# Sharing the look-ahead scan of the next image's magnitude between VectorE and ScalarE, with its own hand-off semaphores

A Trainium2 kernel in raw Bass, reviewed for correctness before it was run.

## The reference

~~~python
import numpy as np
import jax
import jax.numpy as jnp
def _softmax(x, axis=-1):
    return jax.nn.softmax(x, axis=axis)
def _gelu(x):
    return jax.nn.gelu(x, approximate=True)
def _silu(x):
    return jax.nn.silu(x)
def _sigmoid(x):
    return jax.nn.sigmoid(x)
def _layernorm(x, axis=-1, eps=1e-5):
    m = jnp.mean(x, axis=axis, keepdims=True)
    v = jnp.var(x, axis=axis, keepdims=True)
    return (x - m) / jnp.sqrt(v + eps)
def _scatter_add(tgt, idx, src, axis=0):
    return tgt.at[idx].add(src)
def _segment_sum(src, seg, n):
    return jax.ops.segment_sum(src, seg, n)
kernel_name = 'mk_conv_seq_d1_conv_nchw512_70007c'
def setup_inputs(seed: int = 0):
    np.random.seed(seed)
    _w = jnp.asarray
    def _rec_inputs():
        import jax
        import jax.numpy as jnp
        _gk = jax.random.key(seed)
        x = -9.26e-05 + 0.9999 * jax.random.normal(jax.random.fold_in(_gk, 1), (8, 512, 96, 96), jnp.float32)
        return x
    x = _rec_inputs()
    def _L0_conv_setup():
        import jax, jax.numpy as jnp
        import numpy as np
        key = jax.random.key(seed)
        ks = jax.random.split(key, 4)
        B, C, H, W = (8, 512, 96, 96)
        Cq = C // 8
        s = 1.0 / np.sqrt(C)
        return {'x': jax.random.normal(ks[0], (B, C, H, W), jnp.float32), 'Wq': jax.random.normal(ks[1], (Cq, C), jnp.float32) * s, 'bq': jnp.zeros((Cq,), jnp.float32), 'Wk': jax.random.normal(ks[2], (Cq, C), jnp.float32) * s, 'bk': jnp.zeros((Cq,), jnp.float32), 'Wv': jax.random.normal(ks[3], (C, C), jnp.float32) * s, 'bv': jnp.zeros((C,), jnp.float32), 'gamma': jnp.full((1,), 0.1, jnp.float32)}
    _L0_conv_all = _L0_conv_setup()
    _L0_conv_in = {k: v for k, v in _L0_conv_all.items() if k in ('Wq', 'bq', 'Wk', 'bk', 'Wv', 'bv', 'gamma', )}
    del _L0_conv_all
    return {
        "x": x,
        "L0_conv_Wq": _L0_conv_in["Wq"],
        "L0_conv_bq": _L0_conv_in["bq"],
        "L0_conv_Wk": _L0_conv_in["Wk"],
        "L0_conv_bk": _L0_conv_in["bk"],
        "L0_conv_Wv": _L0_conv_in["Wv"],
        "L0_conv_bv": _L0_conv_in["bv"],
        "L0_conv_gamma": _L0_conv_in["gamma"],
    }
def reference(x, L0_conv_Wq, L0_conv_bq, L0_conv_Wk, L0_conv_bk, L0_conv_Wv, L0_conv_bv, L0_conv_gamma):
    import jax
    import jax.numpy as jnp
    def _L0_conv_ref(x, Wq, bq, Wk, bk, Wv, bv, gamma):
        import jax, jax.numpy as jnp
        import numpy as np
        B, C, H, W = x.shape
        q = jnp.einsum('bchw,oc->bohw', x, Wq) + bq[None, :, None, None]
        k = jnp.einsum('bchw,oc->bohw', x, Wk) + bk[None, :, None, None]
        v = jnp.einsum('bchw,oc->bohw', x, Wv) + bv[None, :, None, None]
        eH = jnp.einsum('bchw,bcpw->bhwp', q, k)
        diag = jnp.eye(H, dtype=bool)[None, :, None, :]
        eH = jnp.where(diag, -jnp.inf, eH)
        eW = jnp.einsum('bchw,bchp->bhwp', q, k)
        att = jax.nn.softmax(jnp.concatenate([eH, eW], axis=3), axis=3)
        attH, attW = (att[..., :H], att[..., H:])
        outH = jnp.einsum('bcpw,bhwp->bchw', v, attH)
        outW = jnp.einsum('bchp,bhwp->bchw', v, attW)
        return gamma.reshape(()) * (outH + outW) + x
    def _gn(v, G=32, eps=1e-5):
        B_, C_, H_, W_ = v.shape
        g = v.reshape(B_, G, C_ // G, H_, W_)
        m = jnp.mean(g, axis=(2, 3, 4), keepdims=True)
        s = jnp.var(g, axis=(2, 3, 4), keepdims=True)
        return ((g - m) / jnp.sqrt(s + eps)).reshape(v.shape)
    def _ln_c(v, eps=1e-6):
        m = jnp.mean(v, axis=1, keepdims=True)
        s = jnp.var(v, axis=1, keepdims=True)
        return (v - m) / jnp.sqrt(s + eps)
    def _ln_t(v, eps=1e-5):
        m = jnp.mean(v, axis=-1, keepdims=True)
        s = jnp.var(v, axis=-1, keepdims=True)
        return (v - m) / jnp.sqrt(s + eps)
    def _to_tokens(v):
        B_, C_, H_, W_ = v.shape
        return v.reshape(B_, C_, H_ * W_).transpose(0, 2, 1)
    def _from_tokens(t, like):
        B_, C_, H_, W_ = like.shape
        return t.transpose(0, 2, 1).reshape(B_, C_, H_, W_)
    x = _L0_conv_ref(x, L0_conv_Wq, L0_conv_bq, L0_conv_Wk, L0_conv_bk, L0_conv_Wv, L0_conv_bv, L0_conv_gamma)
    return x
_drawn_inputs = setup_inputs
def setup_inputs(seed=0):
    import zlib
    import numpy as np
    out = dict(_drawn_inputs(seed))
    spreads = {'L0_conv_bq': (0.0, 0.377), 'L0_conv_bk': (0.0, 0.8), 'L0_conv_bv': (0.0, 0.8)}
    factors = {}
    for name, (base, spread) in spreads.items():
        noise = np.random.default_rng([zlib.crc32(name.encode()), seed]).standard_normal(out[name].shape)
        drawn = base * np.exp(spread * noise) if base else spread * noise
        out[name] = jnp.asarray(drawn.astype(out[name].dtype))
    for name, factor in factors.items():
        out[name] = (out[name] * factor).astype(out[name].dtype)
    return out
~~~

## The kernel before

This version passed the check below.

Parts that the change does not touch are left out, as marked.

~~~python
from contextlib import ExitStack
import concourse.bass as bass
from concourse import mybir
F32 = mybir.dt.float32
F16 = mybir.dt.float16
BF16 = mybir.dt.bfloat16
I32 = mybir.dt.int32
ALU = mybir.AluOpType
ACT = mybir.ActivationFunctionType
AX_X = mybir.AxisListType.X
RMAX = bass.bass_isa.ReduceOp.max
P = 128
EXPONENT = 0x7F800000
TOP = 2.0 ** 14
TINY = 2.0 ** -40
MASKED = -1e38
ROW, COL = 0, 1
def criss_cross_attention(nc, x, wqkT, wvT, bqk, bv, gamma, out):
    B, C, H, W = x.shape
    L = H
    assert H == W and C % P == 0 and L <= P
    HW = H * W
    CT = C // P
    CQ = wqkT.shape[1] // 2
    assert 2 * CQ == P
    BLK = 256
    PT = BLK // P
    NB = HW // BLK
    assert BLK % P == 0 and NB % 2 == 0
    SUBS = PT + 1
    ITEMS = NB * SUBS
    G = 4
    NG = L // G
    NP = NG // 2
    PAIRS = 2 * NP
    TT = 2
    TP = CT // TT
    HALF = 2 * NG * TT
    GROUPS = TP * HALF
    VU = 6
    LOADS = GROUPS // TT
    assert LOADS % VU == 0 and CT % TT == 0
    CH = 2 * G * W
    NCH = HW // CH
    SCW = 1536
    SCAN = HW * CT // SCW
    NXT = 2
    AHEAD = 2
    OUTS = 3
    V_OUT = 3
    QK_PIECES = 8
    HEAD = 20
    STATS = 6
    TURN = 10
    S_ITEMS = HEAD + NP + STATS
    T_ITEMS = ITEMS - S_ITEMS
    DEAL = (T_ITEMS - TURN) // 2
    assert T_ITEMS == 2 * DEAL + TURN
    RES_LAG = 2
    STORE_LAG = 14
    PROLOGUE_LAG = 4
    PROLOGUE_SCAN = 4 + 3 * (SCAN - 1) + PROLOGUE_LAG
# ... lines 63 to 67 left out
    vT = nc.dram_tensor("v_pixel_major", [B, HW, CT * 2 * P], F16, kind="Internal").ap()
# ... lines 69 to 72 left out
    qk = nc.dram_tensor("qk_halves", [B, 2, P, HW], F16, kind="Internal").ap()
# ... lines 74 to 91 left out
    k_lo, _ = place("k_lo", [P, HW], F16, at=acc1_at)
    x_next = [place(f"x_next{s}", [P, SCW], F32, at=acc1_at + 2 * HW + s * SCW * 4)[0] for s in range(NXT)]
    at = acc1_at + 2 * HW + NXT * SCW * 4
    njoint, _ = place("njoint", [L, L], F32, at=at)
    shift, _ = place("shift", [L, 2, L], F32, at=at + L * 4)
    scaled, _ = place("scaled", [L, 2, L], F32, at=at + 3 * L * 4)
    factor_rowT, _ = place("factor_rowT", [L, L], F32, at=at + 5 * L * 4)
    assert 2 * HW + NXT * SCW * 4 + 6 * L * 4 <= 4 * HW
    prob_row, prob_row_at = place("prob_row", [L, L, L], F32)
    prob_col, prob_col_at = place("prob_col", [L, L, L], F32)
# ... lines 102 to 107 left out
    FIRST = 6
    x_first = [place(f"x_first{k}", [P, SCW], F32, at=prob_col_at + k * SCW * 4)[0] for k in range(FIRST)]
    assert FIRST * SCW * 4 <= L * L * 4 and SCAN % FIRST == 0 and SCAN % NXT == 0
    wqk_hi, _ = place("wqk_hi", [P, CT, P], F16)
    wqk_lo, _ = place("wqk_lo", [P, CT, P], F16)
# ... lines 113 to 134 left out
    wmax, _ = place("wmax", [P, 3], F32)
    xmax_blk, _ = place("xmax_blk", [P, SCAN], F32)
    xmax_own, _ = place("xmax_own", [P, 1], F32)
    xmax, _ = place("xmax", [P, 1], F32)
# ... lines 139 to 144 left out
    S_FACTOR, O_FACTOR, SCALE_QK, SCALE_V, SCALE_X, BIAS_QK, EVAC_QK, EVAC_V = range(8)
    scales_next, _ = place("scales_next", [P, 8], F32)
    proj, _ = place("proj", [P, 8], F32)
    att_next, _ = place("att_next", [P, 2], F32)
    att, _ = place("att", [P, 2], F32)
    assert base[0] <= nc.sbuf_usable_end
    with ExitStack() as ctx:
        pair = [ctx.enter_context(nc.psum_tensor(f"banks{2 * k}{2 * k + 1}", [P, 2, 512], F32)) for k in range(4)]
        bank = [pair[k // 2][:, k % 2, :] for k in range(8)]
        def sem(name):
            return ctx.enter_context(nc.semaphore(name))
        weights_loaded = sem("weights_loaded")
        ident_zero = sem("ident_zero")
        consts_set = sem("consts_set")
        const_chain = sem("const_chain")
        wmax_own_ready = sem("wmax_own_ready")
        wmax_ready = sem("wmax_ready")
        w_scale_chain = sem("w_scale_chain")
        w_hi_ready = sem("w_hi_ready")
        weights_split = sem("weights_split")
        waits_carried = sem("waits_carried")
        x_first_loaded = [sem(f"x_first_loaded{k}") for k in range(FIRST)]
        x_first_seen = sem("x_first_seen")
        x_next_loaded = [sem(f"x_next_loaded{s}") for s in range(NXT)]
        x_next_seen = sem("x_next_seen")
        xmax_own_ready = sem("xmax_own_ready")
        xmax_ready = sem("xmax_ready")
        scale_chain = sem("scale_chain")
        att_saved = sem("att_saved")
        proj_ready = sem("proj_ready")
        att_ready = sem("att_ready")
        x_loaded = [sem(f"x_loaded{s}") for s in range(2)]
        x_hi_ready = sem("x_hi_ready")
        x_split = sem("x_split")
        v_mm = sem("v_mm")
        v_hi_ready = sem("v_hi_ready")
        v_ready = sem("v_ready")
        v_stored = [sem(f"v_stored{k}") for k in range(V_OUT)]
        qk_mm = sem("qk_mm")
        qk_evac = sem("qk_evac")
        qk_hi_ready = sem("qk_hi_ready")
        qk_ready = sem("qk_ready")
        qk_stored = [sem(f"qk_stored{s}") for s in range(2)]
        qk_loaded = [sem(f"qk_loaded{c}") for c in range(2)]
        s_ready = sem("s_ready")
        nmax_raw = sem("nmax_raw")
        nmax_ready = sem("nmax_ready")
        s_shifted = sem("s_shifted")
# ... lines 193 to 213 left out
        CHAIN = 7
        LINKS = 5
        ROUNDS = {"v": NB * PT // V_OUT, "x": NB // 2, "load": LOADS // VU}
# ... lines 217 to 219 left out
        T_BANK = 6
# ... lines 221 to 228 left out
        def wait_alone(eng, semaphore, value):
            eng.wait_ge(semaphore, value)
            eng.sem_inc(waits_carried, 1)
        def group_at(i):
            return i // HALF, (COL, ROW)[i // (NG * TT) % 2], i // TT % NG, i % TT
# ... lines 234 to 239 left out
        def pair_at(p):
            return (ROW, p) if p < NP else (COL, p - NP)
        def scan_at_pair(p):
            return range(p * SCAN // PAIRS, (p + 1) * SCAN // PAIRS)
        def groups_after(k, items):
            if not items:
                return range(k, k + 1)
            if k < DEAL:
                return range(k * HALF // DEAL, (k + 1) * HALF // DEAL)
            k -= DEAL + TURN
            return range(HALF + k * HALF // DEAL, HALF + (k + 1) * HALF // DEAL) if k >= 0 else range(0)
        block = ctx.enter_context(nc.Block())
        @block.sync
        def _(sp):
            for k in range(V_OUT):
                sp.sem_inc(v_stored[k], 16)
            for s in range(2):
                sp.sem_inc(qk_stored[s], 16)
            for tt in range(TT):
                for c in range(NCH):
                    sp.sem_inc(out_stored[tt][c], 16)
            sp.dma_start(wqk_raw[:, :, :], wqkT.rearrange("(t c) o -> c t o", c=P)).then_inc(weights_loaded, 16)
            sp.dma_start(wv_raw[:, :, :], wvT.rearrange("(t c) o -> c t o", c=P)).then_inc(weights_loaded, 16)
            sp.dma_start(bqk_col[:, :], bqk.rearrange("(c u) -> c u", u=1)).then_inc(weights_loaded, 16)
            with nc.allow_non_contiguous_dma(reason="a few columns of constants"):
                sp.dma_start(bv_col[:, :], bv.rearrange("(t c) -> c t", c=P)).then_inc(weights_loaded, 16)
                sp.dma_start(gamma_col[:, :], gamma.rearrange("(a u) -> a u", u=1).broadcast_to([P, 1])).then_inc(
                    weights_loaded, 16
                )
            def load_next(batch, scan, c):
                sp.wait_ge(x_next_seen, scan * SCAN + c + 1)
                for w in range(0, SCW, SCW // 2):
                    sp.dma_start(
                        x_next[c % NXT][:, w:w + SCW // 2], x_scan[batch, :, c * SCW + w:c * SCW + w + SCW // 2]
                    ).then_inc(x_next_loaded[c % NXT], 16)
            def load_qk(b):
                for s in range(2):
                    wait_alone(sp, qk_stored[s], (b + 1) * (ROUNDS["x"] * 16) + 16)
                for tt in range(TT):
                    for c in range(NCH):
                        wait_alone(sp, out_stored[tt][c], b * (TP * 16) + 16)
                for piece in range(QK_PIECES):
                    c = piece * 2 // QK_PIECES
                    px = slice(piece * HW // QK_PIECES, (piece + 1) * HW // QK_PIECES)
                    sp.dma_start(q_both[0:CQ, px], qk[b, 0, 0:CQ, px]).then_inc(qk_loaded[c], 16)
                    sp.dma_start(q_both[CQ:P, px], qk[b, 1, 0:CQ, px]).then_inc(qk_loaded[c], 16)
                    sp.dma_start(k_hi[0:CQ, px], qk[b, 0, CQ:P, px]).then_inc(qk_loaded[c], 16)
                    sp.dma_start(k_hi[CQ:P, px], qk[b, 0, CQ:P, px]).then_inc(qk_loaded[c], 16)
                    sp.dma_start(k_lo[0:CQ, px], qk[b, 1, CQ:P, px]).then_inc(qk_loaded[c], 16)
                    sp.dma_start(k_lo[CQ:P, px], qk[b, 1, CQ:P, px]).then_inc(qk_loaded[c], 16)
            def load_v(b, n):
                tp, o, h, _ = group_at(n * TT)
                u = n % VU
                if n >= VU:
                    sp.wait_ge(o_mm, b * GROUPS + (n - VU + 1) * TT + ONE0)
                sp.dma_start(
                    v_in[u][:, :, :, :, :].rearrange("p s y a c -> p s (y a c)"),
                    vT_load[o][b, tp, :, h * G:(h + 1) * G, :],
                ).then_inc(v_loaded[u], 16)
            def store_chunk(b, g):
                tp, o, h, tt = group_at(g)
                px = slice(h // 2 * CH, (h // 2 + 1) * CH)
                sp.wait_ge(res_added[tt][h // 2], b * (TP * 16) + tp * 16 + 16)
                sp.dma_start(out_acc[b, tp * TT + tt, :, px], acc[tt][:, px]).then_inc(out_stored[tt][h // 2], 16)
            def batch(b, items):
                load_qk(b)
                if items:
                    for c in range(NXT):
                        load_next((b + 2) % B, b + 1, c)
                for t in range(V_OUT):
                    wait_alone(sp, v_stored[t], (b + 1) * (ROUNDS["v"] * 16) + 16)
                wait_alone(sp, o_mm, b * GROUPS + ONE0)
                for n in range(VU):
                    load_v(b, n)
                for p in range(PAIRS):
                    if items:
                        for c in scan_at_pair(p):
                            if c + NXT < SCAN:
                                load_next((b + 2) % B, b + 1, c + NXT)
                for g in range(GROUPS):
                    tp, o, h, tt = group_at(g)
                    if tt and g // TT + VU < LOADS:
                        load_v(b, g // TT + VU)
                    if g % HALF >= STORE_LAG:
                        tp, o, h, tt = group_at(g - STORE_LAG)
                        if o == ROW and h % 2:
                            store_chunk(b, g - STORE_LAG)
                    if g % HALF == HALF - 1:
                        for last in range(g - STORE_LAG + 1, g + 1):
                            if group_at(last)[2] % 2:
                                store_chunk(b, last)
            with sp.Fori(0, SCAN // FIRST) as i:
                for k in range(FIRST):
                    sp.wait_ge(x_first_seen, i * FIRST + k + 1)
                    sp.dma_start(
                        x_first[k][:, :], x_scan[0, :, bass.ds((i * FIRST + k) * SCW, SCW)]
                    ).then_inc(x_first_loaded[k], 16)
            for c in range(SCAN):
                load_next(1, 0, c)
            with sp.Fori(0, B - 1) as b:
                batch(b, True)
            batch(B - 1, False)
            for tt in range(TT):
                for c in range(NCH):
                    sp.wait_ge(out_stored[tt][c], B * (TP * 16) + 16)
        @block.gpsimd
        def _(pool):
            pool.sem_inc(qk_ready, QK_READY0)
            nc.gpsimd.memset(ident[:, :], 0.0).then_inc(ident_zero, 1)
            nc.gpsimd.memset(diag_bf[:, :, :], 0.0).then_inc(ident_zero, 1)
# ... lines 350 to 363 left out
            pool.wait_ge(wmax_ready, 1)
            def reduce_xmax(scan):
                wait_alone(pool, xmax_own_ready, scan + 1)
                nc.gpsimd.partition_all_reduce(xmax[:, :], xmax_own[:, :], P, RMAX).then_inc(xmax_ready, 1)
                wait_alone(pool, xmax_ready, scan + 1)
            def low_qk(m, n):
                pool.wait_ge(qk_hi_ready, m * NB + n + 1)
# ... lines 371 to 373 left out
            def item(m, i):
                n, sub = divmod(i, SUBS)
                if sub == 0 and n > 0:
                    low_qk(m, n - 1)
                if sub == PT and n == NB - 1:
                    low_qk(m, n)
            def normalise(b, j):
# ... lines 381 to 396 left out
            def batch(b, items):
                LA = AHEAD + 2
# ... lines 399 to 412 left out
                for k in range(T_ITEMS if items else GROUPS):
# ... lines 414 to 416 left out
                            reduce_xmax(b + 2)
                    for g in groups_after(k, items):
                        tp, o, h, tt = group_at(g)
                        if tp == 0 and tt == 0 and g // TT + LA < 2 * NG:
                            normalise(b, g // TT + LA)
                        if g % HALF >= RES_LAG:
                            tp, o, h, tt = group_at(g - RES_LAG)
                            if o == ROW and h % 2:
                                add_residual(b, g - RES_LAG)
                        if g % HALF == HALF - 1:
                            for last in range(g - RES_LAG + 1, g + 1):
                                add_residual(b, last)
            reduce_xmax(0)
            for i in range(ITEMS):
                item(0, i)
                if i == PROLOGUE_SCAN + 2:
                    reduce_xmax(1)
            with pool.Fori(0, B - 1) as b:
                batch(b, True)
            batch(B - 1, False)
        @block.scalar
        def _(act):
            act.sem_inc(e_ready, E0)
            act.sem_inc(col_act, ONE0)
            act.wait_ge(w_scale_chain, 4)
            nc.scalar.activation(wqk_hi[:, :, :], wqk_raw[:, :, :], ACT.Copy, scale=w_scale[:, 0:1]).then_inc(
                w_hi_ready, 1
            )
            nc.scalar.activation(wv_hi[:, :, :], wv_raw[:, :, :], ACT.Copy, scale=w_scale[:, 1:2]).then_inc(
                w_hi_ready, 1
            )
            def load_block(m, n):
                act.wait_ge(x_split, m * NB + n - 2 + SPLIT0 + 1)
                act.dma_start(x_raw[n % 2][:, :, :], x_blk[m % B, :, :, n * BLK:(n + 1) * BLK]).then_inc(
                    x_loaded[n % 2], 16
                )
            def store_v(m, n, j):
                tile = n * PT + j
                k = tile % V_OUT
                act.wait_ge(v_ready, m * (NB * PT) + tile + 1 + V_READY0)
                act.dma_start(
                    vT[m, n * BLK + j * P:n * BLK + (j + 1) * P, :],
                    v_out[k][:, :, :, :].rearrange("p t a c -> p (t a c)"),
                ).then_inc(v_stored[k], 16)
            def store_qk(m, n):
                act.wait_ge(qk_ready, m * NB + n + 1 + QK_READY0)
                px = slice(n * BLK, (n + 1) * BLK)
                act.dma_start(qk_store[m, :, :, px], qk_pair[n % 2][:, :, :]).then_inc(qk_stored[n % 2], 16)
            def split_hi(m, n):
                if n == 0:
                    wait_alone(act, proj_ready, m + 1)
                act.wait_ge(x_loaded[n % 2], m * (ROUNDS["x"] * 16) + (n // 2 + 1) * 16)
                act.wait_ge(qk_mm, m * NB + n - 2 + QK_MM0 + 1)
                nc.scalar.activation(
                    x_hi[n % 2][:, :, :], x_raw[n % 2][:, :, :], ACT.Copy, scale=proj[:, SCALE_X:SCALE_X + 1]
                ).then_inc(x_hi_ready, 1)
            def high_v(m, n, j):
                tile = n * PT + j
                k = tile % V_OUT
                act.wait_ge(v_mm, m * (NB * PT) + tile + 1)
                act.wait_ge(v_stored[k], m * (ROUNDS["v"] * 16) + (tile // V_OUT) * 16 + 16)
                nc.scalar.activation(
                    v_out[k][:, :, 0, :], bank[tile % 2][:, :].rearrange("p (t c) -> p t c", t=CT), ACT.Copy,
                    scale=proj[:, EVAC_V:EVAC_V + 1],
                ).then_inc(v_hi_ready, 1)
            def high_qk(m, n):
                act.wait_ge(qk_evac, m * NB + n + 1 + ONE0)
                act.wait_ge(qk_stored[n % 2], m * (ROUNDS["x"] * 16) + (n // 2) * 16 + 16)
                nc.scalar.copy(qk_pair[n % 2][:, 0, :], qk_f32[:, :]).then_inc(qk_hi_ready, 1)
            def item(m, i):
                n, sub = divmod(i, SUBS)
                if sub == 0:
                    if n > 0:
                        high_qk(m, n - 1)
                    if n + 1 < NB:
                        split_hi(m, n + 1)
                if sub < PT:
                    high_v(m, n, sub)
                if sub > 0:
                    store_v(m, n, sub - 1)
                if sub == 1 and n > 0:
                    store_qk(m, n - 1)
                if i == 1:
                    load_block(m, 2)
                if sub == PT:
                    if n + 3 < NB:
                        load_block(m, n + 3)
                    elif n + 3 - NB < 2:
                        load_block(m + 1, n + 3 - NB)
# ... lines 506 to 508 left out
            def exp_pair(b, p):
                o, q = pair_at(p)
                n = b * PAIRS + p
                act.wait_ge(nmax_ready, n + 1)
                for g in range(G):
                    strip = slice((q * 2 + 1) * G + g, (q * 2 + 1) * G + g + 1)
# ... lines 515 to 518 left out
                    )
                act.wait_ge(s_shifted, n + 1)
                strips = slice(q * 2 * G, q * 2 * G + G)
                nc.scalar.activation(prob[o][:, strips, :], prob[o][:, strips, :], ACT.Exp).then_inc(e_ready, 1)
            def high_parts(b, j):
                o, h = strips_at(j)
                act.wait_ge(pT_ready, b * (2 * NG) + j + 1)
                nc.scalar.activation(
                    parts[o][:, h * G:(h + 1) * G, 0, :], strip_bank[T_BANK + j % 2][:, :, :], ACT.Copy, scale=TOP
                ).then_inc(p_hi_ready, 1)
            def evacuate_column(b, g):
                tp, o, h, tt = group_at(g)
                if h == 0 and tp == 0:
                    wait_alone(act, s_ready, (b + 1) * PAIRS)
                if h == 0 and tp > 0:
                    for c in range(NCH):
                        wait_alone(act, out_stored[tt][c], b * (TP * 16) + tp * 16 + 16)
                act.wait_ge(o_mm, b * GROUPS + g + 1 + ONE0)
                nc.scalar.activation(
                    acc_strips[tt][COL][:, h * G:(h + 1) * G, :], out_bank[g % OUTS], ACT.Identity,
                    scale=att[:, O_FACTOR:O_FACTOR + 1], bias=gbv_col[:, tp * TT + tt:tp * TT + tt + 1],
                ).then_inc(col_act, 1)
            def batch(b, items):
                wait_alone(act, att_ready, b + 1)
                for k in range(HEAD):
                    if items:
                        item(b + 1, k)
                for p in range(PAIRS):
                    if items and p < NP:
                        item(b + 1, HEAD + p)
                    exp_pair(b, p)
                for k in range(STATS):
                    if k == 2:
                        act.wait_ge(shift_ready, b + 1)
                        nc.scalar.activation(scaled[:, :, :], shift[:, :, :], ACT.Exp).then_inc(shift_exp, 1)
                    if items:
                        item(b + 1, HEAD + NP + k)
                for j in range(AHEAD):
                    high_parts(b, j)
                for k in range(T_ITEMS if items else GROUPS):
                    if items:
                        item(b + 1, S_ITEMS + k)
                    for g in groups_after(k, items):
                        tp, o, h, tt = group_at(g)
                        if tp == 0 and tt == 0 and g // TT + AHEAD < 2 * NG:
                            high_parts(b, g // TT + AHEAD)
                        if o == COL and tt == 0:
                            evacuate_column(b, g)
                if items:
                    split_hi(b + 2, 0)
            for n in range(2):
                load_block(0, n)
            split_hi(0, 0)
            for i in range(ITEMS):
                item(0, i)
            split_hi(1, 0)
            with act.Fori(0, B - 1) as b:
                batch(b, True)
            batch(B - 1, False)
        @block.vector
        def _(dve):
            dve.sem_inc(x_first_seen, FIRST)
            dve.sem_inc(x_next_seen, NXT)
            dve.sem_inc(v_ready, V_READY0)
            dve.sem_inc(qk_evac, ONE0)
            dve.sem_inc(x_split, SPLIT0)
            dve.sem_inc(row_added, ONE0)
            dve.sem_inc(col_dve, ONE0)
            dve.sem_inc(p_ready, P0)
            dve.wait_ge(weights_loaded, 5 * 16)
            nc.vector.tensor_scalar(gbv_col[:, :], bv_col[:, :], gamma_col[:, 0:1], None, ALU.mult).then_inc(
                const_chain, 1
            )
            for k, src in enumerate((wqk_raw[:, :, :], wv_raw[:, :, :])):
                nc.vector.tensor_reduce(
                    bound[:, k:k + 1], src, mybir.AxisListType.XY, ALU.max, apply_absolute_value=True
                ).then_inc(const_chain, 1)
            nc.vector.tensor_reduce(wmax_own[:, 2:3], bqk_col[:, :], AX_X, ALU.max, apply_absolute_value=True)
            dve.wait_ge(const_chain, 3)
            nc.vector.tensor_scalar(wmax_own[:, 0:2], bound[:, 0:2], float(C), None, ALU.mult).then_inc(
                wmax_own_ready, 1
            )
            def w_step(k, ins):
                ins.then_inc(w_scale_chain, 1)
                dve.wait_ge(w_scale_chain, k)
            dve.wait_ge(wmax_ready, 1)
# ... lines 605 to 618 left out
            ).then_inc(weights_split, 1)
            def make_scales(scan, has_earlier=True):
                def step(k, ins):
                    ins.then_inc(scale_chain, 1)
                    dve.wait_ge(scale_chain, scan * CHAIN + k)
                dve.wait_ge(xmax_ready, scan + 1)
                nc.vector.tensor_scalar(bound[:, 1:2], xmax[:, :], wmax[:, 1:2], TINY, ALU.mult, ALU.max)
                nc.vector.tensor_scalar(bound[:, 2:3], xmax[:, :], TINY, None, ALU.max)
# ... lines 627 to 678 left out
            def item(m, i):
                n, sub = divmod(i, SUBS)
                if sub == 1 and n + 1 < NB:
                    split_lo(m, n + 1)
                if sub < PT:
# ... lines 684 to 721 left out
            def evacuate_column(b, g):
                tp, o, h, tt = group_at(g)
                if h == 0 and tp == 0:
                    wait_alone(dve, s_ready, (b + 1) * PAIRS)
                    wait_alone(dve, factor_row_ready, b + 1)
                if h == 0 and tp > 0:
                    for c in range(NCH):
                        wait_alone(dve, out_stored[tt][c], b * (TP * 16) + tp * 16 + 16)
                dve.wait_ge(o_mm, b * GROUPS + g + 1 + ONE0)
                nc.vector.tensor_scalar(
                    acc_strips[tt][COL][:, h * G:(h + 1) * G, :], out_bank[g % OUTS], att[:, O_FACTOR:O_FACTOR + 1],
                    gbv_col[:, tp * TT + tt:tp * TT + tt + 1], ALU.mult, ALU.add,
                ).then_inc(col_dve, 1)
            def add_row(b, g):
                tp, o, h, tt = group_at(g)
                if h == 0 and tt == 0:
                    wait_alone(dve, col_act, b * (TP * NG) + (tp + 1) * NG + ONE0)
                if h == 0 and tt == 1:
                    wait_alone(dve, col_dve, b * (TP * NG) + (tp + 1) * NG + ONE0)
                dve.wait_ge(o_mm, b * GROUPS + g + 1 + ONE0)
                a = acc_strips[tt][ROW][:, h * G:(h + 1) * G, :]
                nc.vector.scalar_tensor_tensor(
                    out=a, in0=out_bank[g % OUTS], scalar=att[:, O_FACTOR:O_FACTOR + 1], in1=a,
                    op0=ALU.mult, op1=ALU.add,
                ).then_inc(row_added, 1)
            def see_next(scan, c):
                if c == 0:
                    wait_alone(dve, xmax_own_ready, scan + 1)
                dve.wait_ge(x_next_loaded[c % NXT], scan * (SCAN // NXT * 32) + (c // NXT + 1) * 32)
                nc.vector.tensor_reduce(
                    xmax_blk[:, c:c + 1], x_next[c % NXT][:, :], AX_X, ALU.max, apply_absolute_value=True
                ).then_inc(x_next_seen, 1)
            def see_all(scan):
                wait_alone(dve, x_next_seen, (scan + 1) * SCAN + NXT)
                nc.vector.tensor_reduce(xmax_own[:, :], xmax_blk[:, :], AX_X, ALU.max).then_inc(xmax_own_ready, 1)
            def joint(b):
                link = b * LINKS
                dve.wait_ge(stats_T, b + 1)
                row_nmax, row_esum = stat[0], stat[1]
                nc.vector.tensor_tensor(njoint[:, :], row_nmax, nmax[COL][:, :], ALU.min).then_inc(dve_chain, 1)
                dve.wait_ge(dve_chain, link + 1)
                nc.vector.tensor_tensor(shift[:, ROW, :], njoint[:, :], row_nmax, ALU.subtract)
                nc.vector.tensor_tensor(shift[:, COL, :], njoint[:, :], nmax[COL][:, :], ALU.subtract).then_inc(
                    shift_ready, 1
                )
            def factors(b):
                link = b * LINKS
                row_esum = stat[1]
                dve.wait_ge(shift_exp, b + 1)
                nc.vector.tensor_tensor(shift[:, ROW, :], scaled[:, ROW, :], row_esum, ALU.mult).then_inc(dve_chain, 1)
                nc.vector.tensor_tensor(shift[:, COL, :], scaled[:, COL, :], esum[COL][:, :], ALU.mult).then_inc(
                    dve_chain, 1
                )
                dve.wait_ge(dve_chain, link + 3)
                nc.vector.tensor_tensor(njoint[:, :], shift[:, ROW, :], shift[:, COL, :], ALU.add).then_inc(dve_chain, 1)
                dve.wait_ge(dve_chain, link + 4)
                nc.vector.reciprocal(shift[:, ROW, :], njoint[:, :]).then_inc(dve_chain, 1)
                dve.wait_ge(dve_chain, link + 5)
                nc.vector.tensor_tensor(factor_rowT[:, :], scaled[:, ROW, :], shift[:, ROW, :], ALU.mult)
                nc.vector.tensor_tensor(factor[COL][:, :], scaled[:, COL, :], shift[:, ROW, :], ALU.mult).then_inc(
                    factors_ready, 1
                )
            def factor_row(b):
                dve.wait_ge(factor_T, b + 1)
                nc.vector.tensor_copy(factor[ROW][:, :], stat[2]).then_inc(factor_row_ready, 1)
            def batch(b, items):
                wait_alone(dve, row_added, b * (GROUPS // 2) + ONE0)
                wait_alone(dve, col_act, b * (TP * NG) + ONE0)
                wait_alone(dve, proj_ready, b + 2)
                nc.vector.tensor_copy(att[:, :], att_next[:, :]).then_inc(att_ready, 1)
                dve.wait_ge(att_ready, b + 1)
                for k in range(HEAD):
                    if items:
                        item(b + 1, k)
                for p in range(PAIRS):
                    if items and p < NP:
                        item(b + 1, HEAD + p)
                    score_pair(b, p)
                    if items:
                        for c in scan_at_pair(p):
                            see_next(b + 1, c)
                for k in range(STATS):
                    if k == 0:
                        sum_even(b, PAIRS - 1)
                    if k == 1:
                        joint(b)
                    if k == 2:
                        factors(b)
                    if k == 3:
                        factor_row(b)
                        if items:
                            see_all(b + 1)
                    if items:
                        item(b + 1, HEAD + NP + k)
                for j in range(AHEAD):
                    low_parts(b, j)
                for k in range(T_ITEMS if items else GROUPS):
                    if items:
                        item(b + 1, S_ITEMS + k)
                        if k == 10:
                            make_scales(b + 2)
                    for g in groups_after(k, items):
                        tp, o, h, tt = group_at(g)
                        if tp == 0 and tt == 0 and g // TT + AHEAD < 2 * NG:
                            low_parts(b, g // TT + AHEAD)
                        if o == ROW:
                            add_row(b, g)
                        elif tt == 1:
                            evacuate_column(b, g)
                if items:
                    use_scales(b + 2)
                    split_lo(b + 2, 0)
            with dve.Fori(0, SCAN // FIRST) as i:
                for k in range(FIRST):
                    dve.wait_ge(x_first_loaded[k], i * 16 + 16)
                    nc.vector.tensor_reduce(
                        xmax_blk[:, bass.ds(i * FIRST + k, 1)], x_first[k][:, :], AX_X, ALU.max,
                        apply_absolute_value=True,
                    ).then_inc(x_first_seen, 1)
            dve.wait_ge(x_first_seen, SCAN + FIRST)
            nc.vector.tensor_reduce(xmax_own[:, :], xmax_blk[:, :], AX_X, ALU.max).then_inc(xmax_own_ready, 1)
            make_scales(0, False)
            use_scales(0, False)
            split_lo(0, 0)
            for i in range(ITEMS):
                item(0, i)
                c, late = divmod(i - 4 - PROLOGUE_LAG, 3)
                if late == 0 and 0 <= c < SCAN:
                    see_next(0, c)
                if i == PROLOGUE_SCAN + 1:
                    see_all(0)
                if i == ITEMS - 4:
                    make_scales(1)
            use_scales(1)
            split_lo(1, 0)
            with dve.Fori(0, B - 1) as b:
                batch(b, True)
            batch(B - 1, False)
        @block.tensor
        def _(pe):
            pe.sem_inc(qk_mm, QK_MM0)
            pe.sem_inc(o_mm, ONE0)
            pe.wait_ge(weights_split, 2)
            pe.wait_ge(consts_set, 3)
            def three_products(dst, stationary, moving):
                for t in range(CT):
                    (s_hi, s_lo), (m_hi, m_lo) = stationary(t), moving(t)
                    nc.tensor.matmul(dst, s_hi, m_hi, start=(t == 0), stop=False)
                    nc.tensor.matmul(dst, s_hi, m_lo, start=False, stop=False)
                    last = nc.tensor.matmul(dst, s_lo, m_hi, start=False, stop=(t == CT - 1))
                return last
            def item(m, i):
                n, sub = divmod(i, SUBS)
                s = n % 2
                if sub == 0:
# ... lines 877 to 918 left out
            def attend(b, i):
                tp, o, h, tt = group_at(i)
                if tp == 0 and tt == 0:
                    pe.wait_ge(p_ready, b * (2 * NG) + i // TT + 1 + P0)
                load = i // TT
# ... lines 924 to 941 left out
            def batch(b, items):
# ... lines 943 to 945 left out
                for p in range(PAIRS):
                    if items and p < NP:
                        item(b + 1, HEAD + p)
                    score_pair(b, p)
# ... lines 950 to 963 left out
                for k in range(T_ITEMS if items else GROUPS):
                    if items:
                        item(b + 1, S_ITEMS + k)
                    for g in groups_after(k, items):
                        tp, o, h, tt = group_at(g)
                        if tp == 0 and tt == 0 and g // TT + AHEAD < 2 * NG:
                            transpose_group(b, g // TT + AHEAD)
                        attend(b, g)
# ... lines 972 to 976 left out
def kernel(x, L0_conv_Wq, L0_conv_bq, L0_conv_Wk, L0_conv_bk, L0_conv_Wv, L0_conv_bv, L0_conv_gamma):
# ... lines 978 to 989 left out
    args = [
        nc.dram_tensor(n, a.shape, mybir.dt.from_np(a.dtype), kind="ExternalInput").ap() for n, a in arrays.items()
    ]
    out = nc.dram_tensor("out", arrays["x"].shape, F32, kind="ExternalOutput").ap()
# ... lines 994 to 996 left out
~~~

## The change

The scan of the next image that sets its fp16 scales ran entirely on VectorE. This version leaves the even chunks there and gives the odd chunks, always in slot `x_next[1]`, to ScalarE as an `ACT.Abs` pass whose accumulator output fills the chunk's column of `xmax_blk`. A chunk's sum of magnitudes is never below its maximum, so it can serve as the bound from which the scales are made. `x_next_seen` becomes one semaphore per slot, so each count is raised by one engine only.

~~~diff
--- before.py
+++ after.py
@@ -165,9 +165,9 @@
         waits_carried = sem("waits_carried")
         x_first_loaded = [sem(f"x_first_loaded{k}") for k in range(FIRST)]
         x_first_seen = sem("x_first_seen")
         x_next_loaded = [sem(f"x_next_loaded{s}") for s in range(NXT)]
-        x_next_seen = sem("x_next_seen")
+        x_next_seen = [sem(f"x_next_seen{s}") for s in range(NXT)]
         xmax_own_ready = sem("xmax_own_ready")
         xmax_ready = sem("xmax_ready")
         scale_chain = sem("scale_chain")
         att_saved = sem("att_saved")
@@ -266,9 +266,9 @@
                 sp.dma_start(gamma_col[:, :], gamma.rearrange("(a u) -> a u", u=1).broadcast_to([P, 1])).then_inc(
                     weights_loaded, 16
                 )
             def load_next(batch, scan, c):
-                sp.wait_ge(x_next_seen, scan * SCAN + c + 1)
+                sp.wait_ge(x_next_seen[c % NXT], scan * (SCAN // NXT) + c // NXT + 1)
                 for w in range(0, SCW, SCW // 2):
                     sp.dma_start(
                         x_next[c % NXT][:, w:w + SCW // 2], x_scan[batch, :, c * SCW + w:c * SCW + w + SCW // 2]
                     ).then_inc(x_next_loaded[c % NXT], 16)
@@ -436,8 +436,9 @@
             batch(B - 1, False)
         @block.scalar
         def _(act):
             act.sem_inc(e_ready, E0)
+            act.sem_inc(x_next_seen[1], 1)
             act.sem_inc(col_act, ONE0)
             act.wait_ge(w_scale_chain, 4)
             nc.scalar.activation(wqk_hi[:, :, :], wqk_raw[:, :, :], ACT.Copy, scale=w_scale[:, 0:1]).then_inc(
                 w_hi_ready, 1
@@ -478,8 +479,15 @@
                 nc.scalar.activation(
                     v_out[k][:, :, 0, :], bank[tile % 2][:, :].rearrange("p (t c) -> p t c", t=CT), ACT.Copy,
                     scale=proj[:, EVAC_V:EVAC_V + 1],
                 ).then_inc(v_hi_ready, 1)
+            def see_next(scan, c):
+                if c == 1:
+                    wait_alone(act, xmax_own_ready, scan + 1)
+                act.wait_ge(x_next_loaded[1], scan * (SCAN // NXT * 32) + (c // NXT + 1) * 32)
+                nc.scalar.activation(
+                    x_next[1][:, :], x_next[1][:, :], ACT.Abs, accum_out=xmax_blk[:, c:c + 1]
+                ).then_inc(x_next_seen[1], 1)
             def high_qk(m, n):
                 act.wait_ge(qk_evac, m * NB + n + 1 + ONE0)
                 act.wait_ge(qk_stored[n % 2], m * (ROUNDS["x"] * 16) + (n // 2) * 16 + 16)
                 nc.scalar.copy(qk_pair[n % 2][:, 0, :], qk_f32[:, :]).then_inc(qk_hi_ready, 1)
@@ -546,8 +554,12 @@
                 for p in range(PAIRS):
                     if items and p < NP:
                         item(b + 1, HEAD + p)
                     exp_pair(b, p)
+                    if items:
+                        for c in scan_at_pair(p):
+                            if c % 2 == 1:
+                                see_next(b + 1, c)
                 for k in range(STATS):
                     if k == 2:
                         act.wait_ge(shift_ready, b + 1)
                         nc.scalar.activation(scaled[:, :, :], shift[:, :, :], ACT.Exp).then_inc(shift_exp, 1)
@@ -570,16 +582,19 @@
                 load_block(0, n)
             split_hi(0, 0)
             for i in range(ITEMS):
                 item(0, i)
+                c, late = divmod(i - 4 - PROLOGUE_LAG, 3)
+                if late == 0 and 0 <= c < SCAN and c % 2 == 1:
+                    see_next(0, c)
             split_hi(1, 0)
             with act.Fori(0, B - 1) as b:
                 batch(b, True)
             batch(B - 1, False)
         @block.vector
         def _(dve):
             dve.sem_inc(x_first_seen, FIRST)
-            dve.sem_inc(x_next_seen, NXT)
+            dve.sem_inc(x_next_seen[0], 1)
             dve.sem_inc(v_ready, V_READY0)
             dve.sem_inc(qk_evac, ONE0)
             dve.sem_inc(x_split, SPLIT0)
             dve.sem_inc(row_added, ONE0)
@@ -749,11 +764,12 @@
                     wait_alone(dve, xmax_own_ready, scan + 1)
                 dve.wait_ge(x_next_loaded[c % NXT], scan * (SCAN // NXT * 32) + (c // NXT + 1) * 32)
                 nc.vector.tensor_reduce(
                     xmax_blk[:, c:c + 1], x_next[c % NXT][:, :], AX_X, ALU.max, apply_absolute_value=True
-                ).then_inc(x_next_seen, 1)
+                ).then_inc(x_next_seen[0], 1)
             def see_all(scan):
-                wait_alone(dve, x_next_seen, (scan + 1) * SCAN + NXT)
+                for s in range(NXT):
+                    wait_alone(dve, x_next_seen[s], (scan + 1) * (SCAN // NXT) + 1)
                 nc.vector.tensor_reduce(xmax_own[:, :], xmax_blk[:, :], AX_X, ALU.max).then_inc(xmax_own_ready, 1)
             def joint(b):
                 link = b * LINKS
                 dve.wait_ge(stats_T, b + 1)
@@ -798,9 +814,10 @@
                         item(b + 1, HEAD + p)
                     score_pair(b, p)
                     if items:
                         for c in scan_at_pair(p):
-                            see_next(b + 1, c)
+                            if c % 2 == 0:
+                                see_next(b + 1, c)
                 for k in range(STATS):
                     if k == 0:
                         sum_even(b, PAIRS - 1)
                     if k == 1:
@@ -845,9 +862,9 @@
             split_lo(0, 0)
             for i in range(ITEMS):
                 item(0, i)
                 c, late = divmod(i - 4 - PROLOGUE_LAG, 3)
-                if late == 0 and 0 <= c < SCAN:
+                if late == 0 and 0 <= c < SCAN and c % 2 == 0:
                     see_next(0, c)
                 if i == PROLOGUE_SCAN + 1:
                     see_all(0)
                 if i == ITEMS - 4:
~~~

## The check

The check is the build for the chip, then a run in the instruction-level simulator with its race detector on. The run must end, and the outputs must be finite and agree with the reference within bounds. The ways it can end:

A. it passes
B. a data race: two accesses to the same memory (SBUF, PSUM or DRAM) that nothing orders, a PSUM bank conflict among them
C. a semaphore race: a wait that different increments can meet, or an increment or clear that is not ordered with a wait and can change what the wait sees
D. deadlock or hang: instructions wait on each other for ever, whether the build finds the cycle, the simulator stops, or the run times out
E. NaN or inf turns up in an output or on the way
F. wrong values: finite, but they differ from the reference by more than the check allows
G. a read of memory that was never written or still holds another tile's data, or an access out of bounds
H. the build refuses the kernel: no space, an operand or instruction that the hardware rules do not allow, or a check of the builder such as low-precision accumulation
I. the chip stops the program with an error

## The review, before the run

**Counts on `x_next_seen`.** SCAN = 9216·4/1536 = 24, so each slot has 12 chunks per scan. Each semaphore starts at 1, by `dve.sem_inc(x_next_seen[0], 1)` and `act.sem_inc(x_next_seen[1], 1)`. SP waits for `scan * (SCAN // NXT) + c // NXT + 1`. Chunk 2 of scan 0 needs 2, reached after chunk 0; chunk 0 of scan 1 needs 13 = 1 + 12. `see_all` waits for `(scan + 1) * (SCAN // NXT) + 1` on both slots. One engine raises each, so no foreign increment can meet a wait. Safe.

**`x_next_loaded`.** Two half loads give 32 per chunk. Both consumers wait for the full total, and the next load of a slot follows its `seen` increment. Safe.

**`xmax_blk`.** DVE writes even columns and ACT odd ones, so bytes are disjoint. `see_all` reads after both waits. Overwriting in the next scan follows `wait_alone(act, xmax_own_ready, scan + 1)` at c == 1. `xmax_own_ready` is 1 after the first-image reduction and scan+2 after `see_all(scan)`, so the wait covers the earlier read. Safe.

**`x_next[1]`, now written in place by ACT.** It overlays `acc[1]`. DVE evacuates `acc[1]` only after `see_all`, which waits for ACT's last chunk. Stores of the previous image are covered by the `out_stored` waits in `load_qk`, which precede the DMA that ACT waits for. Safe.

**Deadlock.** With PAIRS = 24, chunk c falls in pair c. ACT sees chunk p after `exp_pair(b, p)`; its load needs only chunks up to p−2. In the prologue DVE's `see_all(0)` at i = 78 needs ACT's chunk 23 at i = 77, and ACT's items through 77 need nothing from DVE past item 78. No cycle.

**Build.** Abs sits in every table set according to the Trainium skill's "ScalarE: Activation LUTs", and the accumulator column is fp32. One more semaphore is harmless.

**Numerics: sum instead of maximum.** The skill's page on ScalarE activation tables says the accumulator adds results along the free dimension. An odd column therefore holds about 1536·0.798 ≈ 1226, and the maximum over partitions and chunks is near 1300. The true maximum is about 5. The bound remains valid but is about 2^8 too large for images 1 to 7.

Precision survives this. x is scaled by about 8 to 16, and the lo half still resolves far below fp32-relevant error. The q/k bound is xmax·C·max|w| ≈ 1300·512·0.19 ≈ 1.27e5. The q/k values are then scaled by about 2^-2 to 2^-3; hi plus lo still gives an absolute error near 2^-22 if fp16 subnormals are kept. Finite disagreement looks unlikely.

**Range of the score factor.** The same bound sets `S_FACTOR`, which must undo the q and k scales: about (bound/TOP)². With the maximum, the bound is about 500 and the factor about 2^-10. Now it is (2^16/2^14)² = 16, or 64 with the other power-of-two rounding.

The diagonal mask is `MASKED = -1e38`, apparently put into the raw scores through `diag_bf`. It stays finite only while the factor is below 3.4. At 16 it becomes −1.6e39, which is −inf in fp32.

On ACT's own strips that would be internal to the activation and exp gives 0. The other strips are shifted first (`s_shifted`) and then go through `nc.scalar.activation(prob[o][:, strips, :], prob[o][:, strips, :], ACT.Exp)`, which has no scale. The scaled, shifted score must therefore already be in `prob_col`, diagonal included, so −inf would be stored there from image 1 on.

Exp of it is 0 and the final output would still be right. The outcome depends on whether non-finite intermediates are refused. The shift itself lies in omitted lines, so a clamp there cannot be excluded.

**Least trusted place:** `accum_out=xmax_blk[:, c:c + 1]`, because the inflated bound reaches `S_FACTOR` and the finite mask.

Chances: A 0.37, B 0.03, C 0.02, D 0.03, E 0.44, F 0.08, G 0.01, H 0.02, I 0.00.

Forecast: E

## The result

The version produced NaN or inf.

~~~text
NonfiniteError: dt.float32@banks45_set+512:[[1024, 96], [1, 96]]_scaled_and_biased has 96 nonfinite elements, 1.0416666666666665%
~~~

## The repair

A later version passed the same check. Against the failing version:

~~~diff
--- before.py
+++ after.py
@@ -7,19 +7,19 @@
 I32 = mybir.dt.int32
 ALU = mybir.AluOpType
 ACT = mybir.ActivationFunctionType
 AX_X = mybir.AxisListType.X
 RMAX = bass.bass_isa.ReduceOp.max
 P = 128
 EXPONENT = 0x7F800000
 TOP = 2.0 ** 14
 TINY = 2.0 ** -40
-MASKED = -1e38
+MASKED = -1e30
 ROW, COL = 0, 1
 def criss_cross_attention(nc, x, wqkT, wvT, bqk, bv, gamma, out):
     B, C, H, W = x.shape
     L = H
     assert H == W and C % P == 0 and L <= P
     HW = H * W
     CT = C // P
     CQ = wqkT.shape[1] // 2
     assert 2 * CQ == P
@@ -634,19 +634,19 @@
             ).then_inc(weights_split, 1)
             def make_scales(scan, has_earlier=True):
                 def step(k, ins):
                     ins.then_inc(scale_chain, 1)
                     dve.wait_ge(scale_chain, scan * CHAIN + k)
                 dve.wait_ge(xmax_ready, scan + 1)
                 nc.vector.tensor_scalar(bound[:, 1:2], xmax[:, :], wmax[:, 1:2], TINY, ALU.mult, ALU.max)
                 nc.vector.tensor_scalar(bound[:, 2:3], xmax[:, :], TINY, None, ALU.max)
                 step(1, nc.vector.tensor_scalar(bound[:, 0:1], xmax[:, :], wmax[:, 0:1], wmax[:, 2:3], ALU.mult, ALU.add))
-                step(2, nc.vector.tensor_scalar(bound[:, 0:1], bound[:, 0:1], TINY, None, ALU.max))
+                step(2, nc.vector.tensor_scalar(bound[:, 0:1], bound[:, 0:1], 1.0, None, ALU.max))
                 step(3, nc.vector.tensor_scalar(
                     floor2[:, :].bitcast(I32), bound[:, :].bitcast(I32), EXPONENT, None, ALU.bitwise_and
                 ))
                 step(4, nc.vector.tensor_scalar(unscale[:, :], floor2[:, :], 1.0 / TOP, None, ALU.mult))
                 step(5, nc.vector.reciprocal(scales_next[:, SCALE_QK:SCALE_X + 1], unscale[:, :]))
                 nc.vector.scalar_tensor_tensor(
                     out=scales_next[:, EVAC_QK:EVAC_V + 1], in0=scales_next[:, SCALE_QK:SCALE_V + 1],
                     scalar=unscale[:, 2:3], in1=w_unscale[:, :], op0=ALU.mult, op1=ALU.mult,
                 )
~~~

## Which parts matter

Each of these was run through the same check:

- only the part of the repair at lines 16 to 16 (from `MASKED = -1e38`) of the failing version: passed the check
- only the part of the repair at lines 643 to 643 (from `step(2, nc.vector.tensor_scalar(bound[:, 0:1], bound[:, 0:1], TINY, No`) of the failing version: produced NaN or inf, as before

## Why

**The lines.** The cause is `nc.scalar.activation(x_next[1][:, :], x_next[1][:, :], ACT.Abs, accum_out=xmax_blk[:, c:c + 1])`, seen together with `MASKED = -1e38`. The first line changes what half of the columns of `xmax_blk` hold. The second, unchanged, was sized for the old contents.

**The arithmetic.** The accumulator adds along the free dimension, as the Trainium skill's "ScalarE activation tables" page states. An odd column now holds a sum of 1536 magnitudes, about 1536·0.798 ≈ 1226 for unit normal data. An even column holds a maximum of about 5. `see_all` takes the larger, so the bound is the sum, roughly 2^8 too large.

`make_scales` forms the q/k bound as `xmax` times `wmax` plus the bias bound. With a largest weight near 0.19, that is about 500 from the maximum and about 1.3e5 from the sum. It keeps the power of two and multiplies by `1.0 / TOP`: about 2^-6 before, 4 or 8 now.

The line that sets `S_FACTOR` is left out. A score is a product of a scaled q and a scaled k, so the factor should be the square of that unscale: about 2^-12 before, 16 or 64 now. The fp32 limit is 3.4e38. A raw masked score of -1e38 survives any factor up to 3.4, so a power of two of 4 or more makes it -inf.

**The message.** `banks45_set+512:[[1024, 96], [1, 96]]` is one strip of 96 partitions by 96 columns, starting at the second bank of a pair. Its size, and its bank if the second group of a pair lies in the second bank, agree with the strips that `exp_pair` takes one at a time, `(q * 2 + 1) * G + g`. Of its 9216 elements, 96 are non-finite. That equals the number of rows, the count of a diagonal; the message does not give their positions. The suffix `_scaled_and_biased` says that the value was caught inside an instruction, after scale and bias. The activation itself is in left-out lines, so this reading is an inference.

By the code, image 0 still takes its bound from `x_first` and `tensor_reduce` with max. Image 1 is thus the first that can fail; the message does not name the image.

**The repair.** The run with only `MASKED = -1e30` passed, so that line removes the fault. The masked score becomes about -1.6e31 or -6.4e31, which is finite, and its exponential is still zero. This cures the overflow at this bound. Under the same reading of the factor, it holds up to about 3.4e8, a q/k bound near 2^28. The sum remains in use as the bound.

The run with only `step(2, ...)` changed from `TINY` to `1.0` failed as before. A bound near 1e5 is far above either floor, so the line changes nothing here.

It does fit the smaller mask. With the floor at 2^-40, the factor could fall to 2^-108 and -1e30 would shrink to about -0.003, which masks nothing. With the floor at 1.0, the factor stays at or above 2^-28 and the mask at or below about -3.7e21. No run shown has inputs that small (not run).

**Not settled.** The exact factor, the raw value that the mask puts into PSUM and the shift on the strips that VectorE handles are in left-out lines. Whether the failing version's output would have matched is not shown either, since the run stopped at the intermediate.

## On a chip

Probably no harm on the strip that the tool named: the Trainium skill's "ScalarE: Activation LUTs" page says `exp` returns 0 for −Inf after the affine, which is what a masked score should give. For the strips shifted first and then passed through a separate `ACT.Exp`, the shift is in left-out lines, so that rests on nothing shown; no chip run is shown.

## The review in hindsight

The review was right, in the letter and in the cause. The deciding step was following the inflated bound past the precision question into the score factor and the fixed constant: "It stays finite only while the factor is below 3.4. At 16 it becomes −1.6e39, which is −inf in fp32."

One flaw is real. It wrote "On ACT's own strips that would be internal to the activation and exp gives 0" and looked for the first failure in the strips stored in `prob_col`. The tool label ends in `_scaled_and_biased`, so an intermediate inside an instruction is itself refused, and the strip appears to be one of ACT's own, which the review had set aside as harmless. Its own condition, "whether non-finite intermediates are refused", applied there as well.

## What to carry to other kernels

When a maximum is replaced by a looser bound, follow the bound into every scale and its inverse, and multiply each fixed sentinel, such as a mask value, by the new factor against 3.4e38. Size a mask from both ends: the largest factor must keep it finite, and the smallest must keep it large enough to mask. A non-finite value between an activation's scale and bias and its function can fail the check even where the function would map it to zero.
